# Decoder layer: scan-based mixing, cross-attention with null keys, ternary feed-forward

A Trainium2 kernel in raw Bass, and a series of changes to it. Each change is traced through the code, then its result is given.

The kernel gives each engine its own instruction stream in one block and orders the streams with counting semaphores. After a first stage over groups of four tiles and a weight-folding phase, every engine walks the same unrolled steps, `for n in range(-2, T + 7)`. One step works on several tiles at once: scores for tile n + 2, attention output for tile n, and feed-forward work on tiles n - 3 to n - 7. PSUM banks 0 to 3 alternate between scores and the gate and up products, bank 6 holds transposed inputs, and bank 7 holds the attention output beside the transposed null-key weights. Most semaphores count tiles, halves of tiles or pairs of tiles, so each wait names the count that its tile must have reached.

## The inputs

The reference program's inputs, by name, type and shape:

~~~text
x: float32 [4, 1024, 256]
ctx_2048: float32 [4, 64, 512]
L0_attn_w_qkva: float32 [256, 768]
L0_attn_gamma: float32 [256]
L0_xattn_Wq: float32 [256, 1024]
L0_xattn_Wkv: float32 [512, 2048]
L0_xattn_null_kv: float32 [2, 64]
L0_xattn_Wout: float32 [1024, 256]
L0_xattn_ln_scale: float32 [256]
L0_xattn_ln_bias: float32 [256]
L0_ffn_w_gate: float32 [1024, 256]
L0_ffn_w_up: float32 [1024, 256]
L0_ffn_w_down: float32 [256, 1024]
~~~

## The kernel

This version passes the check below. Parts that the changes do not touch are left out, as marked.

~~~python
from contextlib import ExitStack
import concourse.bass as bass
from concourse import mybir
F32 = mybir.dt.float32
F32R = mybir.dt.float32r
BF16 = mybir.dt.bfloat16
I16 = mybir.dt.int16
ALU = mybir.AluOpType
ACT = mybir.ActivationFunctionType
AX = mybir.AxisListType
P = 128
MAGIC = 12582912.0
QMAX = 127.0
CLIP = 1e-5
def decoder_layer(nc, x, ctx_in, w_qkva, gamma, Wq, Wkv, null_kv, Wout, ln_scale, ln_bias,
                  w_gate, w_up, w_down, out):
    B, N, D = x.shape
    MK, CTX = ctx_in.shape[1:]
    INNER = Wq.shape[1]
    DH = null_kv.shape[1]
    H = INNER // DH
    FI = w_gate.shape[0]
    T = B * N // P
    TB = N // P
    KD = D // P
    GT = 4
    GN = GT * P
    NG = T // GT
    HC = INNER // P
    J = MK + 1
    BANKS_S = 4
    HB = H // BANKS_S
    CC = CTX // P
    FC = FI // P
    BM = B * MK
# ... lines 36 to 38 left out
    with ExitStack() as stack:
        def sbuf(name, shape, dt=F32):
            return stack.enter_context(nc.sbuf_tensor(name, shape, dt))
        def sem(name):
            return stack.enter_context(nc.semaphore(name))
        psum = stack.enter_context(nc.psum_tensor("psum", [P, 8, 512], F32))
        def bank(b, n=512):
            return psum[:, b, 0:n]
        def banks(b, n):
            return psum[:, b:b + n, :]
        xs = sbuf("xs", [P, T, D])
        VW = sbuf("VW", [P, B, HC, D])
        NP = 5 * H
# ... lines 52 to 92 left out
        qr = sbuf("qr", [P, 2, 2])
        zw = sbuf("zw", [P, 4, 2])
        hw = sbuf("hw", [P, 4])
        with ExitStack() as early:
            region_w = early.enter_context(nc.sbuf_tensor("region_w", [P, KD * B * H * J], F32))
            region_a = early.enter_context(nc.sbuf_tensor("region_a", [P, GT * D + 4 * KD * GN], F32))
            w1hi = early.enter_context(nc.sbuf_tensor("w1hi", [P, KD, 3 * D], F32R))
            w1lo = early.enter_context(nc.sbuf_tensor("w1lo", [P, KD, 3 * D], F32R))
            xT1hi = early.enter_context(nc.sbuf_tensor("xT1hi", [P, 2, KD, GN], F32R))
            xT1lo = early.enter_context(nc.sbuf_tensor("xT1lo", [P, 2, KD, GN], F32R))
            region_b = early.enter_context(nc.sbuf_tensor("region_b", [P, 2048 + 9216], F32))
# ... lines 104 to 109 left out
        def carve(region, spec):
            views, at = {}, 0
            for name, n in spec:
                views[name] = region[:, at:at + n]
                at += n
            assert at <= region.shape[1], (at, region.shape)
            return views
        GD = GT * D
# ... lines 118 to 140 left out
        WN = FI * D // P
# ... lines 142 to 245 left out
        pTn_hi = sem("pTn_hi")
        pTn_ready = sem("pTn_ready")
        vwn_hi = sem("vwn_hi")
        pT0_ready = sem("pT0_ready")
# ... lines 250 to 277 left out
        up_psum = sem("up_psum")
        silu_ready = sem("silu_ready")
        h_ready = sem("h_ready")
        hmax_done = sem("hmax_done")
# ... lines 282 to 287 left out
        def positive(value):
            return not isinstance(value, int) or value > 0
        def registers(eng, *values):
            return [value if isinstance(value, int) else eng.to_reg(value) for value in values]
        def tiles(eng, step, first, lo, hi, last, unroll):
            for n in range(first, lo):
                step(n, n % unroll)
            with eng.Fori(lo // unroll, hi // unroll) as i:
                for u in range(unroll):
                    step(unroll * i + u, u)
            for n in range(hi, last):
                step(n, n % unroll)
        def exists(n, count):
            return not isinstance(n, int) or 0 <= n < count
        def upto(n, count):
            return min(n, count) if isinstance(n, int) else n
        def filling(n):
            return isinstance(n, int) and n < 1
        def late(n):
            return isinstance(n, int) and n >= T
        def hidden(n):
            return h3[1 if isinstance(n, int) and n >= T - 5 and (n - (T - 5)) % 2 == 0 else 0]
        def half(n):
            return n >> 1
        def batch(n):
            b = n >> (TB.bit_length() - 1)
            return b if isinstance(b, int) else b.with_bounds(min_val=0, max_val=B - 1)
        S1 = (-2, 2, NG - 2, NG + 1, 2)
        def steps(step):
            for n in range(-2, T + 7):
                step(n, n % 4)
        block = stack.enter_context(nc.Block())
        @block.sync
        def _(sp):
# ... lines 322 to 354 left out
            sp.dma_start(lb_bc[:, :], ln_bias.rearrange("(o d) -> o d", o=1).broadcast_to([P, D])) \
                .then_inc(ln_loaded, 16)
            def stages2_3(n, u4):
                u, v = u4 % 2, 1 - u4 % 2
                if exists(n - 6, T):
                    sp.wait_ge(nh_ready, n - 5)
                    if positive(n - 7):
                        sp.wait_ge(down_psum, n - 7)
                    sp.dma_start_transpose(nhT3[u], nh3).then_inc(nhT_ready[u], 16)
                if exists(n - 3, T):
                    sp.wait_ge(n3_ready, n - 2)
                    if positive(n - 4):
                        sp.wait_ge(up_psum, n - 4)
                    sp.dma_start_transpose(nT3[:, v, :, :], n3[:, v, :]).then_inc(nT_ready[v], 16)
                if exists(n - 7, T):
                    sp.wait_ge(x3_done, n - 6)
                    sp.dma_start(out_t[:, n - 7, :], xs[:, n - 7, :]).then_inc(stored, 16)
# ... lines 372 to 374 left out
        def _(pool):
# ... lines 376 to 386 left out
            def rounded(i):
                pool.wait_ge(wrecip_done, 1)
                pool.tensor_scalar(raw[i], raw[i], wrecip[:, i:i + 1], MAGIC, ALU.mult, ALU.add) \
                    .then_inc(magic_added, 1)
                pool.wait_ge(magic_added, i + 1)
                pool.tensor_scalar(raw[i], raw[i], 1.0, -MAGIC, ALU.mult, ALU.add).then_inc(round_done, 1)
# ... lines 393 to 408 left out
            pool.wait_ge(ln_loaded, 32)
            def stages2_3(n, u4):
                u, v = u4 % 2, 1 - u4 % 2
                if exists(n - 1, T):
                    pool.wait_ge(y2_ready, n)
# ... lines 414 to 475 left out
        def _(act):
            act.preload_act_table(ACT.Sigmoid)
            def stage1(g, u):
# ... lines 479 to 491 left out
                if exists(g + 2, NG):
# ... lines 493 to 495 left out
                    for t in range(GT):
                        act.activation(xn1[u][:, t, :], xs[:, (g + 2) * GT + t, :], ACT.Identity,
                                       bias=nmr1[:, u, t:t + 1], scale=r1[:, u, t:t + 1]).then_inc(xn1_done, 1)
                if isinstance(g, int) and g == NG - 1:
                    act.wait_ge(ctxT_psum, 1)
# ... lines 501 to 504 left out
            for k in range(KD):
                act.activation(w1hi[:, k, :], w1[:, k, :], ACT.Copy, scale=gcol[:, k:k + 1]).then_inc(w1_hi, 1)
            tiles(act, stage1, *S1)
            act.preload_act_table(ACT.Exp)
# ... lines 509 to 512 left out
            act.activation(wqT[:, 0:HC // 2, :].rearrange("p c n -> p (c n)"),
                           banks(2, 2).rearrange("p b n -> p (b n)"), ACT.Copy, scale=DH ** -0.5) \
                .then_inc(wqT0_ready, 1)
            act.wait_ge(wT_psum, 3)
            act.activation(wdT[:, :, :].rearrange("p k n -> p (k n)"),
                           banks(6, 2).rearrange("p b n -> p (b n)").bitcast(BF16), ACT.Copy).then_inc(wdT_ready, 1)
            def put_bd_upper(i):
                act.wait_ge(fT_psum, i + 1)
                act.wait_ge(bd_zero, 1)
                if positive(i - 1):
                    act.wait_ge(fold_psum, i - 1)
                act.activation(bd[0:DH, i % 2, :, 0, :],
                               psum[0:DH, i % 2, 0:BM].rearrange("p (b j) -> p b j", b=B), ACT.Copy) \
                    .then_inc(bd_upper, 1)
            def put_fold_odd(i):
                act.wait_ge(fold_psum, i + 1)
                pair = i % HC
                src = bank(3 + 2 * (i % 2))
                if i < HC:
                    dst = Mhi[:, 1, :, 2 * pair * J:(2 * pair + 2) * J].rearrange("p b (h j) -> p b h j", h=2)
                    act.activation(dst[:, :, :, 0:MK], src.rearrange("p (b h j) -> p b h j", b=B, h=2),
                                   ACT.Copy).then_inc(fold_odd, 1)
                else:
                    act.activation(VW[:, 2:4, pair, :], src.rearrange("p (b n) -> p b n", b=2), ACT.Copy) \
                        .then_inc(fold_odd, 1)
            def norm2(n, slot):
                act.activation(xn2[:, slot, :], xs[:, n, :], ACT.Identity, bias=nmr2[:, bass.ds(n, 1)],
                               scale=rstd2[:, bass.ds(n, 1)]).then_inc(xn2_ready, 1)
            def norm2_pair(q, r):
                if positive(q - 1):
                    act.wait_ge(xT2_psum, q - 1)
                norm2(2 * q, 2 * r)
                norm2(2 * q + 1, 2 * r + 1)
            def xT2_pair(q, r):
                act.wait_ge(xT2_psum, q + 1)
                if positive(4 * q - 4):
                    act.wait_ge(sim_psum, 4 * q - 4)
                act.activation(xT2hi[:, r, :, :], bank(6).rearrange("p (k n) -> p k n", k=KD), ACT.Copy) \
                    .then_inc(xT2_ready, 1)
            def norm_out(n, v):
                act.wait_ge(nmr3_done, n)
                if positive(n - 2):
                    act.wait_ge(x2_done, n - 2)
                act.activation(y2[:, v, :], bank(7, D), ACT.Identity, bias=sc3[:, v, 2:3],
                               scale=sc3[:, v, 1:2]).then_inc(y2_ready, 1)
            def silu_gate(n, v):
                act.preload_act_table(ACT.Silu)
                act.wait_ge(gate_psum, n - 4)
                act.wait_ge(zw_done, n - 4)
                if positive(n - 5):
                    act.wait_ge(h_ready, n - 5)
                act.activation(sg3, banks(0, 2).rearrange("p b n -> p (b n)"), ACT.Silu,
                               scale=zw[:, (n - 5) % 4, 0:1]).then_inc(silu_ready, 1)
            def norm3(n, v):
                act.wait_ge(nmr4_done, n - 2)
                if positive(n - 4):
                    act.wait_ge(n3_ready, n - 4)
                act.activation(z3[:, v, :], xs[:, n - 3, :], ACT.Identity, bias=sc4[:, v, 2:3],
                               scale=sc4[:, v, 1:2]).then_inc(z_ready, 1)
            put_bd_upper(0)
            for i in range(2 * HC):
                if i + 1 < 2 * HC:
                    put_bd_upper(i + 1)
                put_fold_odd(i)
                if i == HC + 1:
                    act.wait_ge(vwn_psum, 1)
                    act.activation(VWnull[:, :], psum[0:NP, 7, 0:D], ACT.Copy).then_inc(vwn_hi, 1)
                    act.wait_ge(nmr2_done, NG)
                if i in (HC + 1, HC + 4):
                    norm2_pair((i - HC) // 3, (i - HC) // 3)
                if i == HC + 1:
                    act.wait_ge(mnull_put, KD)
                if i in (HC + 3, HC + 6):
                    xT2_pair((i - HC) // 3 - 1, (i - HC) // 3 - 1)
            def stages2_3(n, u4):
                u, v = u4 % 2, 1 - u4 % 2
                even = u4 % 2 == 0 and exists(n, T - 4)
                if exists(n - 1, T):
                    norm_out(n, v)
                if exists(n - 3, T):
                    norm3(n, v)
                if exists(n, T):
                    act.wait_ge(pT0_psum, n + 1)
                    if positive(n):
                        act.wait_ge(out_psum, n)
                    act.activation(pT[:, 0:HC // 2, :], bank(4).rearrange("p (c n) -> p c n", n=P), ACT.Copy) \
                        .then_inc(pT0_ready, 1)
                    act.wait_ge(pTn_psum, n + 1)
                    act.activation(pTn[:, :], psum[0:NP, 7, D:D + P], ACT.Copy).then_inc(pTn_hi, 1)
                    act.wait_ge(pT1_psum, n + 1)
                    act.activation(pT[:, HC // 2:HC, :], bank(5).rearrange("p (c n) -> p c n", n=P), ACT.Copy) \
                        .then_inc(pT1_ready, 1)
                if late(n) and exists(n - 5, T):
                    silu_gate(n, v)
                if exists(n - 6, T):
                    if n - 1 < T:
                        act.wait_ge(qr_done, n - 3)
                    else:
                        act.wait_ge(qrh_done, n - T)
                    if positive(n - 6):
                        act.wait_ge(nh_ready, n - 6)
                    act.activation(nq3, hidden(n - 6), ACT.Copy, scale=qr[:, u, 0:1]).then_inc(hq_done, 1)
                if not late(n) and exists(n - 5, T):
                    silu_gate(n, v)
                if even:
                    act.wait_ge(xT2_psum, half(n) + 1)
                    norm2(n + 4, 2 * (u4 // 2))
                    norm2(n + 5, 2 * (u4 // 2) + 1)
                if even:
                    xT2_pair(half(n) + 2, u4 // 2)
                if exists(n + 2, T):
                    act.wait_ge(sim_sub, 2 * (n + 2) + 2)
                    act.activation(e2[:, u, :], e2[:, u, :], ACT.Exp).then_inc(exp_done, 1)
            steps(stages2_3)
        @block.vector
        def _(dve):
            def absum_of(i):
                dve.wait_ge(ffn_loaded[i], 16)
                dve.tensor_reduce(absum[:, i:i + 1], raw[i], AX.X, ALU.add, apply_absolute_value=True) \
                    .then_inc(absum_done, 1)
            def ternary(i):
                dve.wait_ge(round_done, i + 1)
                dve.tensor_scalar(tern[i], raw[i], 1.0, -1.0, ALU.min, ALU.max).then_inc(tern_ready, 1)
            def xT1_lesser(g, slot):
                dve.wait_ge(xT1_hi, g + 1)
                dve.tensor_tensor(xT1lo[:, slot, :, :], banks(0, 2), xT1hi[:, slot, :, :].bitcast(F32),
                                  ALU.subtract).then_inc(xT1_ready, 1)
            def stage1(g, u):
                v = 1 - u
                if exists(g + 2, NG):
                    dve.wait_ge(x_loaded[min(g + 2, 3) if isinstance(g, int) else 3], 16)
                    for t in range(GT):
                        dve.bn_stats(st1[:, t, :], xs[:, (g + 2) * GT + t, :]).then_inc(st1_done, 1)
                    for t in range(GT):
                        count, = registers(dve, GT * (g + 2) + t + 1)
                        dve.wait_ge(consts_set, 2)
                        dve.wait_ge(st1_done, count)
                        dve.bn_aggr(mv1[:, t, :], st1[:, t, :]).then_inc(mv1_done, 1)
                    dve.wait_ge(mv1_done, GT * (g + 3))
                    dve.tensor_scalar(pw_in[:, 0:GT], mv1[:, :, 1], 1e-5, None, ALU.add).then_inc(pw_in_set, 1)
                    dve.tensor_scalar(pw_in[:, GT:2 * GT], mv1[:, :, 1], 0.0, None, ALU.max) \
                        .then_inc(pw_in_set, 1)
                if isinstance(g, int) and g == -1:
                    xT1_lesser(g + 1, v)
                if exists(g - 1, NG):
                    rows = xs[:, bass.ds((g - 1) * GT, GT), :]
                    dve.wait_ge(yT_psum, g)
                    dve.tensor_tensor(rows, rows, banks(6, 2).rearrange("p b (t d) -> p (b t) d", d=D), ALU.add) \
                        .then_inc(x1_done, 1)
                if exists(g - 1, NG):
                    count, = registers(dve, g)
                    dve.wait_ge(consts_set, 2)
                    dve.wait_ge(x1_done, count)
                    for t in range(GT):
                        dve.bn_stats(st2[:, t, :], xs[:, (g - 1) * GT + t, :]).then_inc(st2_done, 1)
                    for t in range(GT):
# ... lines 669 to 710 left out
                if exists(g, NG):
# ... lines 712 to 715 left out
                    for k in range(KD):
                        dve.tensor_tensor_scan(out=hid[:, u, k, :], data0=hid[:, u, k, :], data1=bank(4 + k),
                                               initial=hid[:, v, k, GN - 1:GN] if u == 1 else 0.0,
                                               op0=ALU.mult, op1=ALU.add).then_inc(hid_done, 1)
                if exists(g + 1, NG) and not (isinstance(g, int) and g == -1):
                    xT1_lesser(g + 1, v)
                if exists(g, NG):
# ... lines 723 to 762 left out
            def null_values():
                dve.wait_ge(nvsel_zero, 1)
                for pair in range(HC):
                    for j in range(2):
                        rows = slice(j * DH, (j + 1) * DH)
                        column = nvsel[rows, :].rearrange("p (c m h) -> p c m h", c=HC, h=H)[:, pair, 0::2, 2 * pair + j]
                        dve.tensor_copy(column, nv[rows, :].broadcast_to([DH, 3])).then_inc(nv_set, 1)
            def put_bd_lower(i):
                dve.wait_ge(fT_psum, i + 1)
                dve.wait_ge(bd_zero, 1)
                if positive(i - 1):
                    dve.wait_ge(fold_psum, i - 1)
                dve.tensor_copy(bd[DH:P, i % 2, :, 1, :],
                                psum[DH:P, i % 2, 0:BM].rearrange("p (b j) -> p b j", b=B)) \
                    .then_inc(bd_lower, 1)
            def put_fold_even(i):
# ... lines 779 to 790 left out
                else:
                    dve.tensor_copy(VW[:, 0:2, pair, :], src[0].rearrange("p (b n) -> p b n", b=2)) \
                        .then_inc(fold_even, 1)
            def xT2_lesser(q, r):
                dve.wait_ge(xT2_ready, q + 1)
                dve.tensor_tensor(xT2lo[:, r, :, :], bank(6).rearrange("p (k n) -> p k n", k=KD), xT2hi[:, r, :, :].bitcast(F32),
                                  ALU.subtract).then_inc(xT2_lo_ready, 1)
            put_bd_lower(0)
            for i in range(2 * HC):
# ... lines 800 to 810 left out
                if i in (HC + 4, HC + 7):
                    xT2_lesser((i - HC - 4) // 3, (i - HC - 4) // 3)
            def softmax_half(n, hh, u):
                scores = banks(2 * hh, 2)[:, :, 0:HB * J].rearrange("p b (h j) -> p b h j", j=J)
                dve.wait_ge(sim_psum, 2 * n + hh + 1)
                if hh == 0:
                    if positive(2 * n - 2):
                        dve.wait_ge(p_ready, 2 * n - 2)
                dve.tensor_reduce(mx[:, hh, :].rearrange("p (b h) -> p b h", h=HB), scores, AX.X, ALU.max) \
                    .then_inc(max_done, 1)
                dve.wait_ge(max_done, 2 * n + hh + 1)
                dve.tensor_tensor(
                    e2[:, u, hh * 2 * HB * J:(hh + 1) * 2 * HB * J].rearrange("p (b h j) -> p b h j", b=2, j=J),
                    scores,
                    mx[:, hh, :].rearrange("p (b h) -> p b h", h=HB).unsqueeze(3).broadcast_to([P, 2, HB, J]),
                    ALU.subtract).then_inc(sim_sub, 1)
            def exp_sum(n, slot):
                dve.wait_ge(exp_done, n + 1)
                dve.tensor_reduce(den[:, :], e2[:, slot, :].rearrange("p (h j) -> p h j", j=J), AX.X, ALU.add) \
                    .then_inc(den_done, 1)
            def exp_sum_reciprocal(n, slot):
                dve.wait_ge(den_done, n + 1)
                dve.reciprocal(rden[:, slot, :], den[:, :]).then_inc(rden_done, 1)
            def hidden_layer(n, v):
                dve.wait_ge(up_psum, n - 4)
                dve.wait_ge(zw_done, n - 4)
                dve.wait_ge(silu_ready, n - 4)
                if late(n):
                    dve.wait_ge(hq_done, n - 6)
                    dve.wait_ge(p_ready, 2 * T)
                elif positive(n - 5):
                    dve.wait_ge(hq_done, n - 5)
                dve.scalar_tensor_tensor(out=hidden(n - 5), in0=banks(2, 2).rearrange("p b n -> p (b n)"),
                                         scalar=zw[:, (n - 5) % 4, 1:2], in1=sg3, op0=ALU.mult, op1=ALU.mult) \
                    .then_inc(h_ready, 1)
            def hidden_max(n, v):
                dve.wait_ge(h_ready, n - 4)
                dve.tensor_reduce(amax[:, v, 0:1], hidden(n - 5), AX.X, ALU.max, apply_absolute_value=True) \
                    .then_inc(hmax_done, 1)
            def hidden_weight(n, v):
                dve.tensor_scalar(hw[:, (n - 5) % 4:(n - 5) % 4 + 1], qs[:, v, 0:1], wscale[:, 2:3], None, ALU.mult) \
                    .then_inc(hw_done, 1)
            def residual(n):
                dve.wait_ge(hw_done, n + 1)
                dve.wait_ge(down_psum, n + 1)
                dve.scalar_tensor_tensor(out=xs[:, n, :], in0=bank(5, D), scalar=hw[:, n % 4:n % 4 + 1],
                                         in1=xs[:, n, :], op0=ALU.mult, op1=ALU.add) \
                    .then_inc(x3_done, 1)
            def stages2_3(n, u4):
                u, v = u4 % 2, 1 - u4 % 2
                head = isinstance(n, int) and n < 0
                if exists(n + 2, T):
                    softmax_half(n + 2, 0, u)
                if head and exists(n + 1, T):
                    exp_sum(n + 1, v)
                    exp_sum_reciprocal(n + 1, v)
                if exists(n + 2, T) and not filling(n):
                    softmax_half(n + 2, 1, u)
                if exists(n, T):
                    dve.wait_ge(pTn_hi, n + 1)
                    lo = pTn[2 * H:3 * H, :]
                    dve.tensor_tensor(lo, psum[2 * H:3 * H, 7, D:D + P], lo.bitcast(F32), ALU.subtract) \
                        .then_inc(pTn_ready, 1)
                if filling(n):
                    softmax_half(n + 2, 1, u)
                if u == 1 and exists(n, T - 3):
                    xT2_lesser(half(n) + 2, u4 // 2)
                if not head and exists(n + 1, T):
                    exp_sum(n + 1, v)
                if exists(n - 2, T):
                    count, free = registers(dve, n - 1, n - 3)
                    dve.wait_ge(consts_set, 2)
                    dve.wait_ge(x2_done, count)
                    if positive(free):
                        dve.wait_ge(nmr4_done, free)
                    dve.bn_stats(st4[:, u, :], xs[:, n - 2, :]).then_inc(st4_done, 1)
                if not head and exists(n + 1, T):
                    exp_sum_reciprocal(n + 1, v)
                if exists(n - 2, T):
                    count, = registers(dve, n - 1)
                    dve.wait_ge(consts_set, 2)
                    dve.wait_ge(st4_done, count)
                    dve.bn_aggr(mv4[:, u, :], st4[:, u, :]).then_inc(mv4_done, 1)
                if not late(n) and exists(n - 5, T):
                    hidden_layer(n, v)
                if exists(n - 3, T):
                    dve.wait_ge(z_ready, n - 2)
                    dve.tensor_reduce(amax[:, v, 1:2], z3[:, v, :], AX.X, ALU.max, apply_absolute_value=True) \
                        .then_inc(zmax_done, 1)
                if not late(n) and exists(n - 5, T):
                    hidden_max(n, v)
                if exists(n, T):
                    count, = registers(dve, n + 1)
                    dve.wait_ge(consts_set, 2)
                    dve.wait_ge(out_psum, count)
                    dve.bn_stats(st3[:, :], bank(7, D)).then_inc(st3_done, 1)
                if exists(n, T):
                    count, = registers(dve, n + 1)
                    dve.wait_ge(consts_set, 2)
                    dve.wait_ge(st3_done, count)
                    dve.bn_aggr(mv3[:, u, :], st3[:, :]).then_inc(mv3_done, 1)
                if exists(n - 3, T):
                    both = slice(0 if exists(n - 5, T) and not late(n) else 1, 2)
                    dve.wait_ge(zmax_done, n - 2)
                    if exists(n - 5, T) and not late(n):
                        dve.wait_ge(hmax_done, n - 4)
                    dve.tensor_scalar(qs[:, v, both], amax[:, v, both], CLIP, 1.0 / QMAX, ALU.max, ALU.mult) \
                        .then_inc(qs_done, 1)
                    dve.wait_ge(qs_done, n - 2)
                    dve.reciprocal(qr[:, v, both], qs[:, v, both]).then_inc(qr_done, 1)
                if exists(n - 3, T):
                    dve.tensor_scalar(zw[:, (n - 3) % 4, :], wscale[:, 0:2], qs[:, v, 1:2], None, ALU.mult) \
                        .then_inc(zw_done, 1)
                if exists(n - 5, T) and not late(n):
                    hidden_weight(n, v)
                if late(n) and exists(n - 5, T):
                    hidden_layer(n, v)
                    hidden_max(n, v)
                    dve.wait_ge(hmax_done, n - 4)
                    dve.tensor_scalar(qs[:, v, 0:1], amax[:, v, 0:1], CLIP, 1.0 / QMAX, ALU.max, ALU.mult) \
                        .then_inc(qsh_done, 1)
                    dve.wait_ge(qsh_done, n - T + 1)
                    dve.reciprocal(qr[:, v, 0:1], qs[:, v, 0:1]).then_inc(qrh_done, 1)
                    hidden_weight(n, v)
                if late(n):
                    residual(n - 7)
                if exists(n - 7, T) and not late(n):
                    residual(n - 7)
            steps(stages2_3)
        @block.tensor
        def _(pe):
            def group(dst, terms):
                for i, (lhsT, rhs) in enumerate(terms):
                    mm = pe.matmul(dst, lhsT, rhs, start=i == 0, stop=i == len(terms) - 1)
                return mm
            pe.wait_ge(ident_set, 4)
            pe.wait_ge(consts_set, 3)
            def stage1(g, u):
                v = 1 - u
                def project(part, k, b):
                    at = part * D + k * P
                    terms = [(w[:, kk, at:at + P], xT[:, u, kk, :])
                             for w, xT in ((w1hi, xT1hi), (w1lo, xT1hi), (w1hi, xT1lo)) for kk in range(KD)]
                    for i, (lhsT, rhs) in enumerate(terms):
                        if i == 2 * KD:
                            pe.wait_ge(xT1_ready, g + 1)
                        mm = pe.matmul(bank(b), lhsT, rhs, start=i == 0, stop=i == len(terms) - 1)
                    return mm
                if exists(g, NG):
                    pe.wait_ge(w1_split, KD)
                    pe.wait_ge(xT1_hi, g + 1)
                    if positive(2 * g):
                        pe.wait_ge(hid_done, 2 * g)
# ... lines 964 to 1007 left out
            def weight_T(i):
                pe.wait_ge(tern_ready, i + 1)
                outer, inner = (FI // P, KD) if i < 2 else (KD, FC)
                for k in range(inner):
                    for o in range(outer):
                        at = (k * outer + o) * P
                        dst = bank(2 + 2 * i + at // 1024).bitcast(BF16)[:, at % 1024:at % 1024 + P]
                        mm = pe.transpose(dst, tern[i][:, (o * inner + k) * P:(o * inner + k + 1) * P], ident16[:, :])
                mm.then_inc(wT_psum, 1)
            def wq_T(part):
                for c_ in range(part * HC // 2, (part + 1) * HC // 2):
                    for k in range(KD):
                        mm = pe.transpose(psum[:, 2 + c_ // 2, (c_ % 2) * D + k * P:(c_ % 2) * D + (k + 1) * P],
                                          wq_raw[:, k, c_ * P:(c_ + 1) * P], ident[:, :])
                mm.then_inc(wqT_psum, 1)
            def kv_T(i):
                pe.wait_ge(ctxT_ready, 1)
                pe.wait_ge(wk_loaded if i < HC else wv_loaded, 16)
                if positive(i - 1):
                    pe.wait_ge(bd_upper, i - 1)
                if positive(i - 1):
                    pe.wait_ge(bd_lower, i - 1)
                w, pair = (wk if i < HC else wv), i % HC
                group(bank(i % 2, BM), [(w[:, k, pair * P:(pair + 1) * P], ctxT[:, k, :]) for k in range(CC)]) \
                    .then_inc(fT_psum, 1)
# ... lines 1033 to 1054 left out
            def pair_T(q, r):
                pe.wait_ge(xn2_ready, 2 * q + 2)
                if positive(q):
                    pe.wait_ge(xT2_lo_ready, q)
                for k in range(KD):
                    for t in range(2):
                        mm = pe.transpose(psum[:, 6, k * 2 * P + t * P:k * 2 * P + (t + 1) * P],
                                          xn2[:, 2 * r + t, k * P:(k + 1) * P], ident[:, :])
                mm.then_inc(xT2_psum, 1)
# ... lines 1064 to 1075 left out
            for i in range(2 * HC):
# ... lines 1077 to 1085 left out
                if i in (HC + 2, HC + 5):
                    pair_T((i - HC) // 3, (i - HC) // 3)
            def scores_half(n, hh, u4, q, b):
                pe.wait_ge(xT2_lo_ready, q + 1)
                if positive(2 * n - 1 + hh):
                    pe.wait_ge(sim_sub, 2 * n - 1 + hh)
                if positive(n - 7):
                    pe.wait_ge((silu_ready, h_ready)[hh], n - 7)
                for g in (2 * hh, 2 * hh + 1):
                    mm = group(bank(g, HB * J),
                               [(xT[:, (u4 // 2) % 2, k, (u4 % 2) * P:(u4 % 2 + 1) * P],
                                 m[:, k, b, g * HB * J:(g + 1) * HB * J])
                                for k in range(KD) for xT, m in ((xT2hi, Mhi), (xT2hi, Mlo), (xT2lo, Mhi))])
                mm.then_inc(sim_psum, 1)
            pe.wait_ge(vwn_ready, 1)
            pe.wait_ge(fold_even, 2 * HC)
            pe.wait_ge(fold_odd, 2 * HC)
            pe.wait_ge(mnull_put, KD)
            pe.wait_ge(xT2_lo_ready, 2)
            def gate_up(n, slot):
                pe.wait_ge(nT_ready[slot], 16 * ((n - 5) // 2 + 1))
                pe.wait_ge(sim_sub, upto(2 * n + 5, 2 * T))
                if positive(n - 5):
                    pe.wait_ge(silu_ready, n - 5)
                for j in range(2):
                    mm = group(bank(j), [(nT3[:, slot, k, :], wgT[:, k, j * 512:(j + 1) * 512]) for k in range(KD)])
                mm.then_inc(gate_psum, 1)
                pe.wait_ge(sim_sub, upto(2 * n + 6, 2 * T))
                if positive(n - 5):
                    pe.wait_ge(h_ready, n - 5)
                for j in range(2):
                    mm = group(bank(2 + j), [(nT3[:, slot, k, :], wuT[:, k, j * 512:(j + 1) * 512]) for k in range(KD)])
                mm.then_inc(up_psum, 1)
            def stages2_3(n, u4):
                u, v = u4 % 2, 1 - u4 % 2
                if exists(n + 2, T):
                    scores_half(n + 2, 0, (u4 + 2) % 4, half(n + 2 - u), batch(n + 2))
                    if not filling(n):
                        scores_half(n + 2, 1, (u4 + 2) % 4, half(n + 2 - u), batch(n + 2))
                elif not late(n):
                    gate_up(n, v)
                if exists(n, T):
                    pe.wait_ge(p_ready, 2 * n + 2)
                    if positive(n):
                        pe.wait_ge(pT0_ready, n)
                    for i in range(HC // 2):
                        mm = pe.transpose(psum[:, 4, i * P:(i + 1) * P], p2[:, u, i * P:(i + 1) * P], ident[:, :])
                    mm.then_inc(pT0_psum, 1)
                    if positive(n):
                        pe.wait_ge(pT1_ready, n)
                    if positive(n - 7):
                        pe.wait_ge(x3_done, n - 7)
                    for i in range(HC // 2):
                        at = (HC // 2 + i) * P
                        mm = pe.transpose(psum[:, 5, i * P:(i + 1) * P], p2[:, u, at:at + P], ident[:, :])
                    mm.then_inc(pT1_psum, 1)
                    if positive(n):
                        pe.wait_ge(y2_ready, n)
                    pe.transpose(psum[0:NP, 7, D:D + P], p2[:, u, H * MK:], ident[:, :]).then_inc(pTn_psum, 1)
                if filling(n):
                    scores_half(n + 2, 1, (u4 + 2) % 4, half(n + 2 - u), batch(n + 2))
                if exists(n + 2, T) and exists(n - 5, T):
                    gate_up(n, v)
                if exists(n, T):
                    pe.wait_ge(pTn_ready, n + 1)
                    pe.wait_ge(pT0_ready, n + 1)
                    for pair in range(HC // 2):
                        pe.matmul(bank(7, D), pT[:, pair, :], VW[:, batch(n), pair, :], start=pair == 0, stop=False)
                if exists(n, T):
                    pe.wait_ge(pT1_ready, n + 1)
                    for pair in range(HC // 2, HC):
                        pe.matmul(bank(7, D), pT[:, pair, :], VW[:, batch(n), pair, :], start=False, stop=False)
                    pe.matmul(bank(7, D), pTn[:, :], VWnull[:, :], start=False, stop=True).then_inc(out_psum, 1)
                if u == 0 and exists(n, T - 4):
                    pair_T(half(n) + 2, u4 // 2)
                if isinstance(n, int) and n >= T - 1 and exists(n - 4, T):
                    gate_up(n + 1, u)
                if exists(n - 7, T):
                    pe.wait_ge(nhT_ready[v], 16 * ((n - 7) // 2 + 1))
                    pe.wait_ge(pT1_ready, upto(n + 1, T))
                    if positive(n - 7):
                        pe.wait_ge(x3_done, n - 7)
                    group(bank(5, D), [(nhT3[v][:, k, :], wdT[:, k, :]) for k in range(FC)]) \
                        .then_inc(down_psum, 1)
            steps(stages2_3)
_INS = ['x', 'ctx_2048', 'L0_attn_w_qkva', 'L0_attn_gamma', 'L0_xattn_Wq', 'L0_xattn_Wkv', 'L0_xattn_null_kv',
        'L0_xattn_Wout', 'L0_xattn_ln_scale', 'L0_xattn_ln_bias', 'L0_ffn_w_gate', 'L0_ffn_w_up', 'L0_ffn_w_down']
def kernel(**inputs):
    import numpy as _np
    import concourse.bacc as _bacc
    from concourse import mybir as _mybir
    from concourse.bass_utils import run_bass_kernel_spmd as _run
    nc = _bacc.Bacc("TRN2", target_bir_lowering=False, num_devices=1)
    arrays, args = {}, []
    for name in _INS:
        a = _np.ascontiguousarray(inputs[name])
        arrays[f"in_{name}_dram"] = a
        args.append(nc.dram_tensor(f"in_{name}_dram", a.shape, _mybir.dt.from_np(a.dtype), kind="ExternalInput").ap())
    shape = arrays["in_x_dram"].shape
    args.append(nc.dram_tensor("out_dram", shape, _mybir.dt.float32, kind="ExternalOutput").ap())
    decoder_layer(nc, *args)
    r = _run(nc, [arrays], core_ids=[0])
    return r.results[0]["out_dram"]
~~~

## The check

Each version is built for the chip and then run in the instruction-level simulator with its race detector on. The run must end, and the outputs must be finite and agree with the reference within bounds. A version can fail by a data race (a PSUM bank conflict among them), a semaphore race, a deadlock, NaN or inf, wrong values, a read of memory that it has not written, or a refusal by the build. The simulator fills memory that was never written with NaN and refuses most reads of bytes that still belong to an earlier tile.

## Change 1, to the kernel above

~~~diff
--- before.py
+++ after.py
@@ -589,7 +589,7 @@
                 even = u4 % 2 == 0 and exists(n, T - 4)
                 if exists(n - 1, T):
                     norm_out(n, v)
-                if exists(n - 3, T):
+                if late(n) and exists(n - 3, T):
                     norm3(n, v)
                 if exists(n, T):
                     act.wait_ge(pT0_psum, n + 1)
@@ -614,6 +614,8 @@
                     act.activation(nq3, hidden(n - 6), ACT.Copy, scale=qr[:, u, 0:1]).then_inc(hq_done, 1)
                 if not late(n) and exists(n - 5, T):
                     silu_gate(n, v)
+                if not late(n) and exists(n - 3, T):
+                    norm3(n, v)
                 if even:
                     act.wait_ge(xT2_psum, half(n) + 1)
                     norm2(n + 4, 2 * (u4 // 2))
@@ -859,6 +861,8 @@
             def stages2_3(n, u4):
                 u, v = u4 % 2, 1 - u4 % 2
                 head = isinstance(n, int) and n < 0
+                if u == 1 and exists(n, T - 3):
+                    xT2_lesser(half(n) + 2, u4 // 2)
                 if exists(n + 2, T):
                     softmax_half(n + 2, 0, u)
                 if head and exists(n + 1, T):
@@ -897,8 +901,6 @@
                     dve.wait_ge(z_ready, n - 2)
                     dve.tensor_reduce(amax[:, v, 1:2], z3[:, v, :], AX.X, ALU.max, apply_absolute_value=True) \
                         .then_inc(zmax_done, 1)
-                if not late(n) and exists(n - 5, T):
-                    hidden_max(n, v)
                 if exists(n, T):
                     count, = registers(dve, n + 1)
                     dve.wait_ge(consts_set, 2)
@@ -909,6 +911,8 @@
                     dve.wait_ge(consts_set, 2)
                     dve.wait_ge(st3_done, count)
                     dve.bn_aggr(mv3[:, u, :], st3[:, :]).then_inc(mv3_done, 1)
+                if not late(n) and exists(n - 5, T):
+                    hidden_max(n, v)
                 if exists(n - 3, T):
                     both = slice(0 if exists(n - 5, T) and not late(n) else 1, 2)
                     dve.wait_ge(zmax_done, n - 2)
~~~

The change runs `norm3` after `silu_gate` in steps that are not late, moves the non-late `hidden_max` behind the `mv3` statistics, and adds an `xT2_lesser` call at the head of the vector engine's step while keeping the existing one. Two things are to be checked: whether `xT2_lesser` runs once per pair, keeping `xT2_lo_ready` in step with its waiters, and whether `z_ready` arrives without a circular wait.

Before the step loop the vector engine runs `xT2_lesser` for pairs 0 and 1, so `xT2_lo_ready` enters at 2. In step n = 1 the guard `u == 1 and exists(n, T - 3)` now stands at two places, and both call `xT2_lesser(half(n) + 2, u4 // 2)`, pair 2 into slot 0. The head call raises the count to 3. The second, behind the subtract on `pTn`, writes the slot again and raises it to 4.

In step n = 2 the tensor engine scores tile 4 with q = 2, and `pe.wait_ge(xT2_lo_ready, q + 1)` asks for 3, which the head call supplied. Its waits for `sim_sub` at 7 and `pTn_ready` at 2 also end ahead of the second write. The matmul therefore reads `xT2lo` unordered against that write. Both calls name the same operands, but nothing orders the second one's write against this read.

`z_ready` closes: `silu_gate` needs vector counts of steps n - 2 and n - 1 and, through `gate_psum`, the softmax that opens step n, and `hidden_layer` takes `silu_ready` before the `z_ready` wait, matching the scalar order.

Verdict: it fails with a data race.

Result: the version failed with a data race.

~~~text
RaceCondition: Single-core race (core 0)
READ(xT2lo) without proper synchronization with prior op WRITE(xT2lo) which is DVE instruction #353, but this READ is only synchronized with DVE instructions through #352.
Prior Instruction I-3484 : DVE TensorTensor wait:S[xT2_ready]>=3 out=[dt.float32r@xT2lo_set:[[1024, 128], [1, 512]]] in=[dt.float32@psum_set+3072:[[4096, 128], [1, 512]], dt.float32@xT2hi_set:[[1024, 128], [1, 512]]] op=AluOpType.subtract  update:S[xT2_lo_ready]++1
Current Instruction I-6041 :  PE Matmult out=[dt.float32@psum_set:[[4096, 128], [1, 260]]] in=[dt.float32r@Mhi_set:[[8320, 128], [1, 260]], dt.float32r@xT2lo_set:[[1024, 128], [1, 128]]] start_tensor_calc=False stop_tensor_calc=False tile_size=(128, 128) tile_position=(0, 0) 
~~~

## Change 2, to the kernel above

~~~diff
--- before.py
+++ after.py
@@ -589,7 +589,7 @@
                 even = u4 % 2 == 0 and exists(n, T - 4)
                 if exists(n - 1, T):
                     norm_out(n, v)
-                if exists(n - 3, T):
+                if late(n) and exists(n - 3, T):
                     norm3(n, v)
                 if exists(n, T):
                     act.wait_ge(pT0_psum, n + 1)
@@ -614,6 +614,8 @@
                     act.activation(nq3, hidden(n - 6), ACT.Copy, scale=qr[:, u, 0:1]).then_inc(hq_done, 1)
                 if not late(n) and exists(n - 5, T):
                     silu_gate(n, v)
+                if not late(n) and exists(n - 3, T):
+                    norm3(n, v)
                 if even:
                     act.wait_ge(xT2_psum, half(n) + 1)
                     norm2(n + 4, 2 * (u4 // 2))
@@ -897,8 +899,6 @@
                     dve.wait_ge(z_ready, n - 2)
                     dve.tensor_reduce(amax[:, v, 1:2], z3[:, v, :], AX.X, ALU.max, apply_absolute_value=True) \
                         .then_inc(zmax_done, 1)
-                if not late(n) and exists(n - 5, T):
-                    hidden_max(n, v)
                 if exists(n, T):
                     count, = registers(dve, n + 1)
                     dve.wait_ge(consts_set, 2)
@@ -909,6 +909,8 @@
                     dve.wait_ge(consts_set, 2)
                     dve.wait_ge(st3_done, count)
                     dve.bn_aggr(mv3[:, u, :], st3[:, :]).then_inc(mv3_done, 1)
+                if not late(n) and exists(n - 5, T):
+                    hidden_max(n, v)
                 if exists(n - 3, T):
                     both = slice(0 if exists(n - 5, T) and not late(n) else 1, 2)
                     dve.wait_ge(zmax_done, n - 2)
~~~

The change runs `norm3` after `silu_gate` instead of near the step's start when the step is not late, and moves the non-late `hidden_max` behind the `mv3` statistics. Two things are to be checked: whether `z_ready` reaches `n - 2` without `silu_gate` waiting on later vector work, and whether `hidden_max` fills `amax` from the intended `hidden(n - 5)` before `qs` reads it.

`silu_gate(n, v)` waits for `gate_psum` and `zw_done` at n - 4 and `h_ready` at n - 5. The vector engine raises `zw_done` once per step from n = 3, so n - 4 belongs to step n - 2; `h_ready` counts from n = 5, so n - 5 belongs to step n - 1. `gate_up` needs `sim_sub` up to 2n + 6, given by the `softmax_half` calls that open vector step n. The vector engine then runs `hidden_layer`, which waits for `silu_ready` at n - 4, and only afterwards waits for `z_ready` at n - 2. The scalar engine now issues `silu_gate` and then `norm3`, the same order, so no circle forms.

`hidden_layer` writes `hidden(n - 5)` and brings `h_ready` to n - 4, the count `hidden_max` waits for. It now passes behind `bn_stats` and `bn_aggr`, which write `st3` and `mv3`. Their `out_psum` count comes from matmuls that wait for `pTn_ready`, `pT0_ready` and `pT1_ready`, all supplied earlier in the step. `hidden_max` writes `amax[:, v, 0:1]`, and `dve.wait_ge(hmax_done, n - 4)` still stands before `qs` reads it.

Verdict: it passes the check.

Result: the version passed the check.

## Change 3, on top of change 2

~~~diff
--- before.py
+++ after.py
@@ -562,7 +562,7 @@
                 if positive(n - 5):
                     act.wait_ge(h_ready, n - 5)
                 act.activation(sg3, banks(0, 2).rearrange("p b n -> p (b n)"), ACT.Silu,
-                               scale=zw[:, (n - 5) % 4, 0:1]).then_inc(silu_ready, 1)
+                               scale=zw[:, v, 0:1]).then_inc(silu_ready, 1)
             def norm3(n, v):
                 act.wait_ge(nmr4_done, n - 2)
                 if positive(n - 4):
~~~

The change makes `silu_gate` take its scale from `zw[:, v, 0:1]` instead of `zw[:, (n - 5) % 4, 0:1]`. Two things are to be checked: whether slot `v` of `zw` holds the scale of tile `n - 5` at every step, and whether the wait for `zw_done` at `n - 4` orders that read against every vector write to the same slot.

At step n the argument v is 1 - n % 2, which equals (n - 5) % 2. The vector engine stored tile n - 5's scales in step n - 2, in slot (n - 5) % 4. The two agree where (n - 5) % 4 is 0 or 1. At n = 7 tile 2's scale lies in slot 2, yet v is 0 and `silu_gate` reads tile 0's. Half of the steps therefore read a wrong scale, which shows only when outputs are compared.

`act.wait_ge(zw_done, n - 4)` orders the read behind tile n - 5's write and holds back no later write. In the mismatched steps v equals (n - 3) % 4, the slot that vector step n itself writes. For n < T, `hidden_layer` precedes that write and waits for `silu_ready` at n - 4. At n = T, a multiple of GT = 4, v and (n - 3) % 4 are both 1, and the late step writes `zw` before `hidden_layer`.

The vector engine's last scalar count by then is `z_ready` at n - 2, from the `norm3` issued ahead of `silu_gate`. The write of `zw` is unordered against the read, and this is met during execution, before any comparison.

Verdict: it fails with a data race.

Result: the version failed with a data race.

~~~text
RaceCondition: Single-core race (core 0)
WRITE(zw) without proper synchronization with prior op READ(zw) which is Activation instruction #379, but this WRITE is only synchronized with Activation instructions through #378.
Prior Instruction I-2609 : ACT Activation wait:S[h_ready]>=27 out=[dt.float32@region_c_set:[[3968, 128], [1, 1024]]] in=[dt.float32@psum_set:[[4096, 128], [1, 1024]], 0, dt.float32@zw_set+2:[[8, 128], [1, 1]], 0] func=ActivationFunctionType.Silu  update:S[silu_ready]++1
[cut]
~~~

## Change 4, to the kernel above

~~~diff
--- before.py
+++ after.py
@@ -1147,7 +1147,6 @@
                 if exists(n + 2, T) and exists(n - 5, T):
                     gate_up(n, v)
                 if exists(n, T):
-                    pe.wait_ge(pTn_ready, n + 1)
                     pe.wait_ge(pT0_ready, n + 1)
                     for pair in range(HC // 2):
                         pe.matmul(bank(7, D), pT[:, pair, :], VW[:, batch(n), pair, :], start=pair == 0, stop=False)
~~~

The change removes the tensor engine's wait on `pTn_ready` before the output matmuls into `bank(7, D)`. Two things are to be checked: whether the remaining waits place the vector engine's in-place subtract on `pTn` before the matmul that reads `pTn`, and whether they place that subtract's read of PSUM bank 7 before the first matmul writes the bank.

The scalar engine copies bank 7 into `pTn` and raises `pTn_hi`; the vector engine then subtracts in place on rows 2H to 3H and raises `pTn_ready`. The output matmuls' remaining waits ahead of the one that reads `pTn` are `pT0_ready` and `pT1_ready` at n + 1, both raised by scalar copies. The second copy follows the `pTn` copy on the scalar queue but does not wait for the vector engine, so the subtract is left unordered against that matmul.

Both reads of `psum[..., 7, D:D + P]`, scalar copy and vector subtract, sit in the bank where `pe.matmul(bank(7, D), pT[:, pair, :], ...)` writes columns 0 to D. The first of these matmuls now has in its block no wait but `pT0_ready`, and that count is raised by the scalar copy ahead of the `pTn` copy. The write to bank 7 can therefore meet the scalar read of the same bank in shared quadrants. The Trainium skill's page "PSUM — Partial Sum Buffer" makes this a collision even at disjoint columns.

The tensor engine issues this matmul before the one that reads `pTn`, so the bank conflict is met first.

Verdict: it fails with a data race.

Result: the version failed with a data race.

~~~text
PsumBankConflict: PSUM bank conflict (core 0): PE WRITE(psum) and the earlier Activation READ(psum) both use PSUM bank 7, partitions 0-31, and nothing orders them: the earlier instruction is Activation instruction #97 and engine PE is only synchronized with Activation instructions through #96. Two engines may not access one 2048-byte PSUM bank within the same 32-partition quadrant at the same time, reads included and whether or not their bytes overlap (here partitions 0-79 on Activation and 0-127 on PE): the bank is one single-ported RAM per partition and the hardware does not arbitrate. On trn2 the NEFF runs to completion and NRT reports TRAINIUM_NC_ERROR_TYPE_PSUM_COLLISION (NRT_EXEC_COMPLETED_WITH_ERR, code 1004), a colliding read can return corrupted data and a colliding Activation or DVE write is mostly dropped; measured for every pairing of a PE write, an Activation read or write and a DVE read or write in one block, clean across quadrants and across banks. Order the two with a semaphore wait, or put them on different banks. (neuron-cc's scheduler fences such pairs, in a pass concourse does not run; Tile serializes the accesses to each PSUM bank.)
[cut]
~~~
